# A change to a kernel

A Trainium2 kernel in Tile for eight cores. Each change is traced through the code before it is run; then its result is given, and at the end why.

## The inputs

From the reference program:

~~~python
kernel_name = 'mk_seq_preln_d1_jaxref_r8_f33dcc'
~~~

The reference program's inputs, by name, type and shape, before any split over the cores:

~~~text
L0_attn_X: bfloat16 [1, 2048, 256]
L0_attn_ln_g: bfloat16 [256]
L0_attn_ln_b: bfloat16 [256]
L0_attn_Wq: bfloat16 [256, 256]
L0_attn_bq: bfloat16 [256]
L0_attn_Wk: bfloat16 [256, 256]
L0_attn_bk: bfloat16 [256]
L0_attn_Wv: bfloat16 [256, 256]
L0_attn_bv: bfloat16 [256]
L0_attn_Wo: bfloat16 [256, 256]
L0_attn_bo: bfloat16 [256]
L0_ffn_SU_ug: bfloat16 [256]
L0_ffn_SU_dp: bfloat16 [1024]
L0_ffn_Wscale_ug: bfloat16 [2048]
L0_ffn_Wscale_dp: bfloat16 [256]
L0_ffn_W_up: bfloat16 [1024, 256]
L0_ffn_W_gate: bfloat16 [1024, 256]
L0_ffn_W_down: bfloat16 [256, 1024]
~~~

## The kernel

This version passes the check below.

~~~python
import itertools
import numpy as np
import ml_dtypes
import concourse.bass as bass
from concourse import mybir
dt = mybir.dt
AF = mybir.ActivationFunctionType
ALU = mybir.AluOpType
AX = mybir.AxisListType
BF, F32, I32 = dt.bfloat16, dt.float32, dt.int32
G = [list(range(8))]
NEG = -1.0e9
EPS = 1e-5
MARGIN = 280.0
KEYS = 64
PACE = 220
LMAX = 1e30
def _had(n):
    h = np.array([[1.0]], np.float32)
    while h.shape[0] < n:
        h = np.block([[h, h], [h, -h]])
    return h
def _blk(a):
    return a.reshape(2, 128, 256).transpose(1, 0, 2).reshape(128, 512)
_CW = {}
NC0 = 128 * 3 + 2
def _consts():
    p = np.arange(128)
    tri = np.where(p[:, None] > p[None, :], NEG, 0.0)
    hm = np.zeros((128, 2), np.float32)
    for h in range(2):
        for o in (0, 64):
            hm[o + 16 * h:o + 16 * h + 16, h] = 1.0
            hm[o + 32 + h, h] = 1.0
    half = np.concatenate([np.eye(128)[:, 64 * (r % 2):64 * (r % 2) + 64] for r in range(8)], 1)
    parts = [
        ("ident", np.eye(128)),
        ("tri", tri),
        ("maskq", np.concatenate([tri.T[:, 0:64]] * 2, 1)),
        ("hm", hm),
        ("maskf", tri.T),
        ("H", _blk(_had(256) / 16.0)),
        ("Hp", _had(128)),
        ("Hn", -_had(128)),
        ("half", half),
    ]
    off = 0
    for n, a in parts:
        _CW[n] = (off, off + a.shape[1])
        off += a.shape[1]
    return np.concatenate([a for _, a in parts], 1).astype(np.float32).astype(ml_dtypes.bfloat16)
def input_shard_spec():
    ax = ("core_a", "core_b", "hbm")
    return {
        "L0_attn_Wq": (None, ax),
        "L0_attn_Wk": (None, ax),
        "L0_attn_Wv": (None, ax),
        "L0_attn_bq": (ax,),
        "L0_attn_bk": (ax,),
        "L0_attn_bv": (ax,),
        "L0_ffn_W_up": (ax, None),
        "L0_ffn_W_gate": (ax, None),
        "L0_ffn_W_down": (ax, None),
        "L0_ffn_Wscale_dp": (ax,),
    }
def kernel(tc, ins, outs):
    nc = tc.nc
    V, A, T, P, SY = nc.vector, nc.scalar, nc.tensor, nc.gpsimd, nc.sync
    I = {k.split("_", 1)[1]: v for k, v in ins.items()}
    out = outs[0]
    cdram = nc.inline_tensor(_consts(), name="consts")
    ncw = cdram.shape[1] - 512
    eng = mybir.EngineType
    with (
        tc.tile_pool(name="sb", bufs=1) as sb,
        tc.tile_pool(name="wk", bufs=2) as wk,
        tc.tile_pool(name="pp", bufs=5) as pp,
        tc.tile_pool(name="psS", bufs=2, space=bass.MemoryType.PSUM) as psS,
        tc.tile_pool(name="psA", bufs=1, space=bass.MemoryType.PSUM) as psA,
        tc.tile_pool(name="psM", bufs=3, space=bass.MemoryType.PSUM) as psM,
    ):
        def m(shape, d, name):
            return psM.tile(shape, d, name=name, tag="m")
        def cc(n, a=None, b=None):
            o, e = _CW[n]
            return cst[:, o + (a or 0): (e if b is None else o + b)]
        def gather(dst, src):
            with tc.collective(replica_groups=G, shared_outs=[dst], sems=1) as cl:
                (r,) = cl.sems
                inc = cl.remote_dma_broadcast_einops(dst, src, remote_sem=r, repeat="R p f -> S p R f")
                cl.wait_inc(r, inc, acquire=[dst])
        xs = sb.tile([128, 2, 256], BF, name="xs")
        xr = I["attn_X"][0].rearrange("(c r j) d -> r c j d", c=4, r=8)
        cst = sb.tile([128, ncw], BF, name="cst")
        gb = sb.tile([128, 2, 2], BF, name="gb")
        wraw = sb.tile([128, 3, 2, 32], BF, name="wraw")
        braw = sb.tile([1, 3, 32], BF, name="braw")
        with tc.manual_schedule(engines={eng.SP, eng.Activation}):
            pid = SY.partition_id()
            for t in range(2):
                SY.dma_start(xs[:, t, :], xr[bass.ds(pid, 1), 2 * t:2 * t + 2].rearrange("r c j d -> (r c) j d"))
            A.dma_start(cst[:, 0:NC0], cdram[:, 0:NC0])
            A.dma_start(gb[:, 0, :], I["attn_ln_g"].rearrange("(k p) -> p k", p=128))
            A.dma_start(gb[:, 1, :], I["attn_ln_b"].rearrange("(k p) -> p k", p=128))
            for i, n in ((1, "k"), (0, "q")):
                A.dma_start(wraw[:, i], I[f"attn_W{n}"].rearrange("(k p) c -> p k c", p=128))
            wsu = sb.tile([128, 2, 1], BF, name="wsu")
            wn = sb.tile([128, 2, 256], BF, name="wn")
            wsd = sb.tile([32, 1], BF, name="wsd")
            wd = sb.tile([32, 1024], BF, name="wd")
            su = sb.tile([128, 2], BF, name="su")
            sd = sb.tile([128, 8], BF, name="sd")
            x4 = sb.tile([64, 2, 256], BF, name="x4")
            bob = sb.tile([128, 256], BF, name="bob")
            wo = sb.tile([128, 2, 256], BF, name="wo")
            wqk = sb.tile([128, 2, 128], BF, name="wqk")
            brow = sb.tile([1, 128], BF, name="brow")
            hs = sb.tile([128, 64], BF, name="hs")
            SY.dma_start(wsu[:], I["ffn_Wscale_ug"].rearrange("(g r p) -> p g r", g=2, r=8)[:, :, bass.ds(pid, 1)])
            SY.dma_start(wn[:, 0, :], I["ffn_W_up"][:, :])
            SY.dma_start(wn[:, 1, :], I["ffn_W_gate"][:, :])
            SY.dma_start(wsd[:], I["ffn_Wscale_dp"].rearrange("(p o) -> p o", o=1))
            SY.dma_start(wd[:], I["ffn_W_down"][:, :])
            for i, n in ((1, "k"), (0, "q"), (2, "v")):
                SY.dma_start(braw[:, i, :], I[f"attn_b{n}"].rearrange("(o c) -> o c", o=1))
            SY.dma_start(cst[:, NC0:ncw], cdram[:, NC0:ncw])
            SY.dma_start(wraw[:, 2], I["attn_Wv"].rearrange("(k p) c -> p k c", p=128))
            SY.dma_start(su[:], I["ffn_SU_ug"].rearrange("(k p) -> p k", p=128))
            SY.dma_start(sd[:], I["ffn_SU_dp"].rearrange("(k p) -> p k", p=128))
            SY.dma_start(bob[:], I["attn_bo"].rearrange("(o d) -> o d", o=1).to_broadcast([128, 256]))
            SY.dma_start(x4[:].unsqueeze(1), xr[bass.ds(pid, 1), 2:4].rearrange("r c j d -> j r c d"))
            SY.dma_start(hs[:].unsqueeze(1), cdram[:, ncw:ncw + 512].rearrange("p (r n) -> p r n", r=8)[:, bass.ds(pid, 1), :])
            SY.dma_start(wo[:], I["attn_Wo"].rearrange("(k p) d -> p k d", p=128))
        warm = sb.tile([128, 512], BF, name="warm")
        onesr = sb.tile([1, 128], BF, name="onesr")
        onec = sb.tile([128, 1], BF, name="onec")
        gbf = sb.tile([128, 2, 2], F32, name="gbf")
        bcol = sb.tile([128, 3], F32, name="bcol")
        hmf = sb.tile([128, 2], F32, name="hmf")
        bvb = sb.tile([128, 32], F32, name="bvb")
        nb = sb.tile([128, 2, 256], BF, name="nb")
        xnT = sb.tile([128, 2, 2, 2, 64], BF, name="xnT")
        xa = [sb.tile([128, 8, 2, 64], BF, name=f"xa{c}") for c in range(2)]
        xa23 = sb.tile([128, 8, 2, 2, 64], BF, name="xa23")
        mhalf = sb.tile([128, 1], F32, name="mhalf")
        qT = [sb.tile([128, 512], BF, name=f"qT{c}") for c in range(4)]
        kT = [sb.tile([128, 2, 512], BF, name=f"kT{c}") for c in range(4)]
        va = [sb.tile([128, 4, 2, 32], BF, name=f"va{c}") for c in range(4)]
        cm = [sb.tile([128, 4, 128], BF, name=f"cm{c}") for c in range(4)]
        kz = sb.tile([128, 2, KEYS], BF, name="kz")
        xb01 = sb.tile([128, 256], F32, name="xb01")
        xb = sb.tile([64, 2, 256], F32, name="xb")
        flg = sb.tile([128, 4, 8], F32, name="flg")
        ans = [sb.tile([128, 8, 32], BF, name=f"an{c}") for c in range(4)]
        rcv = [sb.tile([128, 8, 32], BF, name=f"rcv{c}") for c in range(4)]
        fl = sb.tile([128, 2], BF, name="fl")
        flall = sb.tile([128, 8, 2], BF, name="flall")
        wall = sb.tile([128, 8, 768], BF, name="wall")
        oall = {c: sb.tile([128 if c == 0 else 64, 8, 256], BF, name=f"oall{c}") for c in (0, 2)}
        oal = sb.tile([64, 8, 2, 128], BF, name="oal")
        def tok(c, k):
            return xa[c][:, :, k, :] if c < 2 else xa23[:, :, c - 2, k, :]
        def clear(c):
            P.memset(va[c][:], 0.0)
            P.memset(va[c][:, :, :, 16:17], 1.0)
            P.memset(cm[c][:], 0.0)
        mvs = [sb.tile([128, 2], F32, name=f"mv{t}") for t in range(2)]
        rss = [sb.tile([128, 1], F32, name=f"rs{t}") for t in range(2)]
        def stats(t):
            st = wk.tile([128, 6], F32, name="st")
            V.bn_stats(st[:], xs[:, t, :])
            V.bn_aggr(mvs[t][:], st[:])
            ve = wk.tile([128, 1], F32, name="ve")
            V.tensor_scalar(ve[:], mvs[t][:, 1:2], 1.0 + EPS, EPS * EPS, ALU.mult, ALU.add)
            P.tensor_tensor(rss[t][:], ve[:], mhalf[:], ALU.pow)
        def own(t):
            V.tensor_scalar(nb[:, t, :], xs[:, t, :], mvs[t][:, 0:1], rss[t][:], ALU.subtract, ALU.mult)
            if t == 0:
                V.tensor_copy(gbf[:], gb[:])
            pt = m([128, 2, 2, 64], BF, "pt")
            for k in range(2):
                T.transpose(pt[:, k].rearrange("p c n -> p (c n)"), nb[:, t, 128 * k:128 * k + 128], cc("ident"))
            for k in range(2):
                V.tensor_scalar(xnT[:, t, :, k, :], pt[:, k], gbf[:, 0, k:k + 1], gbf[:, 1, k:k + 1], ALU.mult, ALU.add)
            if t == 0:
                with tc.collective(replica_groups=G, shared_outs=[xa[0][:], xa[1][:]], sems=2) as cl:
                    for c in range(2):
                        inc = cl.remote_dma_broadcast_einops(
                            xa[c][:].rearrange("p R k n -> p R (k n)"), xnT[:, 0, c].rearrange("p k n -> p (k n)"),
                            remote_sem=cl.sems[c], repeat="R p f -> S p R f")
                    for c in range(2):
                        cl.wait_inc(cl.sems[c], inc, acquire=[xa[c][:]])
            else:
                gather(xa23[:].rearrange("p R c k n -> p R (c k n)"), xnT[:, 1].rearrange("p c k n -> p (c k n)"))
        def biases():
            pb_ = m([128, 33], F32, "pbias")
            T.matmul(pb_[:, 0:1], lhsT=brow[:], rhs=onesr[:, 0:1], start=True, stop=True)
            T.matmul(pb_[:, 1:33], lhsT=onesr[:], rhs=braw[:, 2, :], start=True, stop=True)
            V.tensor_copy(bcol[:, 0:1], pb_[:, 0:1])
            V.tensor_scalar(bcol[:, 1:3], hmf[:], pb_[:, 0:1], None, ALU.mult)
            V.tensor_copy(bvb[:], pb_[:, 1:33])
        def proj(c):
            p = m([128, 512], F32, "pj")
            for k in range(2):
                T.matmul(p[:], lhsT=wqk[:, k, :], rhs=tok(c, k), start=k == 0, stop=k == 1)
            return p
        def evac_kz(p):
            for h in range(2):
                A.activation(kz[0:64, h], p[64:128, 0:KEYS], AF.Identity, bias=bcol[64:128, 1 + h:2 + h], scale=hmf[64:128, h:h + 1])
        def evac_k(c, p, e=None):
            for h in range(2):
                if e is A:
                    A.activation(kT[c][0:64, h], p[64:128], AF.Identity, bias=bcol[64:128, 1 + h:2 + h], scale=hmf[64:128, h:h + 1])
                else:
                    V.tensor_scalar(kT[c][0:64, h], p[64:128], hmf[64:128, h:h + 1], bcol[64:128, 1 + h:2 + h], ALU.mult, ALU.add)
        def evac_q(c, p):
            V.tensor_scalar(qT[c][:], p[:], bcol[:, 0:1], None, ALU.add)
        def proj_max(c):
            mx = wk.tile([128, 4, 2], F32, name="mx")
            pm = m([128, 4, 2, KEYS], F32, "pm")
            for j in range(4):
                first = c == 0 and j == 0
                T.matmul(pm[:, j], lhsT=qT[c][:, 128 * j:128 * j + 128], rhs=kz[:], start=True, stop=not first)
                if first:
                    T.matmul(pm[:, j].rearrange("p h n -> p (h n)"), lhsT=cc("ident"), rhs=cc("maskq"), start=False, stop=True)
            V.tensor_reduce(mx[:], pm[:], axis=AX.X, op=ALU.max)
            set_shift(c, mx)
        def set_shift(c, mx):
            V.tensor_scalar(cm[c][:, :, 32:34], mx[:], -1.0, -MARGIN, ALU.mult, ALU.add)
        def proj_shift(c, split=False):
            if split:
                ps = psS.tile([128, 4, 128], F32, name="ps0", tag="S")
            else:
                ps = m([128, 4, 128], F32, "ps")
            for j in range(4):
                T.matmul(ps[:, j, :], lhsT=cm[c][:, j, :], rhs=cc("ident"), start=True, stop=True)
            pf = ps[32:64].rearrange("p j n -> p (j n)")
            if split:
                V.tensor_copy(qT[c][32:64, 0:256], pf[:, 0:256])
                A.copy(qT[c][32:64, 256:512], pf[:, 256:512])
            else:
                V.tensor_copy(qT[c][32:64], pf)
        def project(c):
            for k in range(2):
                yield 262, 0
                if k == 0:
                    p = m([128, 512], F32, "pj")
                T.matmul(p[:], lhsT=wqk[:, k, :], rhs=tok(c, k), start=k == 0, stop=k == 1)
            evac_q(c, p)
            yield 270, 1
            proj_max(c)
            yield 270, 2
            proj_shift(c)
            evac_k(c, p)
            yield from values(c)
        def values(c):
            for j in range(4):
                if j % 2 == 0:
                    yield 210, 0
                if j == 0:
                    pv = m([128, 4, 32], F32, "pv")
                for e in range(2):
                    po = pv[64 * e:64 * e + 64, j, :]
                    for k in range(2):
                        T.matmul(po, lhsT=tok(c, k)[:, 2 * j + e, :],
                                 rhs=wraw[:, 2, k, :], start=k == 0, stop=k == 1)
            V.tensor_tensor(va[c][:, :, :, 0:16], pv[:].rearrange("p j (h r) -> p j h r", h=2),
                            bvb[:].rearrange("p (h r) -> p h r", h=2).unsqueeze(1).to_broadcast([128, 4, 2, 16]), ALU.add)
        accs, Ss, prs, done = {}, {}, {}, {}
        def span(c, kb):
            return max(0, 128 * (kb - 4 * c))
        def scores(c, kb):
            kc, kj, q0, diag = kb // 4, kb % 4, span(c, kb), kb == 15
            S = Ss[c, kb] = psS.tile([128, 2, 512], F32, name="S", tag="S")
            for h in range(2):
                T.matmul(S[:, h, q0:512], lhsT=kT[kc][:, h, 128 * kj:128 * kj + 128], rhs=qT[c][:, q0:512],
                         start=True, stop=not diag)
                if diag:
                    T.matmul(S[:, h, q0:q0 + 128], lhsT=cc("ident"), rhs=cc("tri"), start=False, stop=True)
        def exps(c, kb):
            q0 = span(c, kb)
            pr = prs[c, kb] = pp.tile([128, 2, 512], BF, name="pr")
            A.activation(pr[:, :, q0:512], Ss.pop((c, kb))[:, :, q0:512], AF.Exp, scale=0.25)
            if 4 * c <= kb < 15:
                P.affine_select(out=pr[:, :, q0:q0 + 128], in_=pr[:, :, q0:q0 + 128], pattern=[[0, 2], [1, 128]],
                                compare_op=ALU.is_ge, fill=zero, base=0, channel_multiplier=-1)
        def av(c, kb):
            kc, kj = kb // 4, kb % 4
            if kb == 0:
                accs[c] = psA.tile([128, 4, 2, 17], F32, name="acc", tag="acc")
                T.matmul(accs[c][:].rearrange("p j h r -> p (j h r)"), lhsT=warm[:, 0:128], rhs=warm[:, 0:136], start=True, stop=True)
            pr = prs.pop((c, kb))
            for j in range(max(0, kb - 4 * c), 4):
                for h in range(2):
                    T.matmul(accs[c][:, j, h, :], lhsT=pr[:, h, 128 * j:128 * j + 128], rhs=va[kc][:, kj, h, 0:17],
                             start=False, stop=True, skip_group_check=True)
            done[c] = done.get(c, 0) + 1
            if done[c] == 4 * c + 4:
                rl = wk.tile([128, 4, 2], F32, name="rl")
                V.reciprocal(rl[:], accs[c][:, :, :, 16])
                for e in range(2):
                    V.tensor_tensor(ans[c][:].rearrange("p (j e) (h r) -> p j e h r", e=2, h=2)[:, :, e], accs[c][:, :, :, 0:16],
                                    rl[:].unsqueeze(3).to_broadcast([128, 4, 2, 16]), ALU.mult)
                V.tensor_scalar(flg[:, c].rearrange("p (s h) -> p s h", h=2), accs[c][:, :, :, 16], LMAX, None, ALU.is_le)
                send(c)
        def send(c):
            with tc.collective(replica_groups=G, shared_outs=[rcv[c][:]], sems=1) as cl:
                (r,) = cl.sems
                inc = cl.remote_dma_broadcast_einops(rcv[c][:], ans[c][:], remote_sem=r, rearrange="R p S f -> S p R f")
                cl.wait_inc(r, inc, acquire=[rcv[c][:]])
        def own_flags():
            V.tensor_reduce(fl[:, 0:1], flg[:].rearrange("p c s -> p (c s)"), axis=AX.X, op=ALU.min)
            V.tensor_copy(fl[:, 1:2], fl[:, 0:1])
        wsuf = sb.tile([128, 2, 1], F32, name="wsuf")
        suf = sb.tile([128, 2], F32, name="suf")
        wdf = sb.tile([32, 1], F32, name="wdf")
        wsc = sb.tile([128, 2, 256], BF, name="wsc")
        wds = sb.tile([32, 1024], BF, name="wds")
        wT = sb.tile([128, 2, 256], BF, name="wT")
        wdt = sb.tile([128, 8, 32], BF, name="wdt")
        mine = sb.tile([128, 768], BF, name="mine")
        def prep_scale():
            A.copy(wsuf[:], wsu[:])
            for g in range(2):
                A.activation(wsc[:, g, :], wn[:, g, :], AF.Copy, scale=wsuf[:, g, :])
            A.mul(wdf[:], wsd[:], 1.0 / 32)
            A.activation(wds[:], wd[:], AF.Copy, scale=wdf[:])
        def prep_up():
            pw = m([128, 2, 2, 128], BF, "pw")
            for k in range(2):
                for g in range(2):
                    T.transpose(pw[:, k, g, :], wsc[:, g, 128 * k:128 * k + 128], cc("ident"))
            V.tensor_copy(wT[:], pw[:].rearrange("p k g n -> p k (g n)"))
        def prep_down():
            pd = m([128, 8, 32], BF, "pd")
            for j in range(8):
                T.transpose(pd[:, j, :], wds[:, 128 * j:128 * j + 128], cc("ident")[0:32, 0:32])
            V.tensor_copy(wdt[:], pd[:])
        def prep_hup():
            ph1 = m([128, 2, 256], F32, "ph1")
            for k in range(2):
                for j in range(2):
                    T.matmul(ph1[:, k, :], lhsT=cc("H", 256 * j + 128 * k, 256 * j + 128 * k + 128), rhs=wT[:, j, :],
                             start=j == 0, stop=j == 1)
            for k in range(2):
                V.tensor_scalar(mine[:, 256 * k:256 * k + 256], ph1[:, k, :], suf[:, k:k + 1], None, ALU.mult)
        def hdown():
            for lo in range(0, 8, 2):
                yield 300, 0
                if lo == 0:
                    ph = m([128, 8, 32], F32, "ph")
                prep_hdown(ph, lo, lo + 2)
        def prep_hdown(ph, lo, hi):
            h8 = _had(8)
            for i in range(lo, hi):
                for j in range(8):
                    T.matmul(ph[:, i, :], lhsT=cc("Hp" if h8[i, j] > 0 else "Hn"), rhs=wdt[:, j, :],
                             start=j == 0, stop=j == 7)
            if hi == 8:
                V.tensor_tensor(mine[:, 512:768].rearrange("p (i o) -> p i o", i=8), ph[:],
                                sd[:].unsqueeze(2).to_broadcast([128, 8, 32]), ALU.mult)
        def gate_up(dst, c0, lo, hi, u):
            for i in range(lo, hi):
                for k in range(2):
                    T.matmul(dst[:, i - lo, :], lhsT=wall[:, i, 256 * k + c0:256 * k + c0 + 128], rhs=u[:, k, :],
                             start=k == 0, stop=k == 1)
        def down(po, zs, lo, hi):
            for i in range(lo, hi):
                T.matmul(po[:], lhsT=zs[:, i - lo, :], rhs=wall[:, :, 512 + 32 * i:544 + 32 * i], start=i == 0, stop=i == 7)
        def tail(cs, last):
            nt, c = 64 * len(cs), cs[0]
            hot = heat if last else (lambda n: None)
            res = xb01[:] if c == 0 else xb[:, c - 2, :]
            yield 70 * len(cs), 0
            pa = m([128, 2, nt], F32, "pa")
            for k in range(2):
                for e, ce in enumerate(cs):
                    T.matmul(pa[:, k, 64 * e:64 * e + 64], lhsT=rcv[ce][:, 4 * k:4 * k + 4, :].rearrange("p r f -> p (r f)"),
                             rhs=hs[:], start=True, stop=True)
            aT = wk.tile([128, 2, nt], BF, name="aT")
            V.tensor_copy(aT[:], pa[:])
            yield 262, 1
            px = m([nt, 256], F32, "px")
            for k in range(2):
                T.matmul(px[:], lhsT=aT[:, k, :], rhs=wo[:, k, :], start=k == 0, stop=k == 1)
            x2 = wk.tile([nt, 256], F32, name="x2")
            V.tensor_tensor(x2[:], px[:], res, ALU.add)
            st = wk.tile([nt, 6], F32, name="st2")
            V.bn_stats(st[:], x2[:])
            mv = wk.tile([nt, 2], F32, name="mv2")
            V.bn_aggr(mv[:], st[:])
            rs = wk.tile([nt, 1], F32, name="rs2")
            ve = wk.tile([nt, 1], F32, name="ve2")
            V.tensor_scalar(ve[:], mv[:, 1:2], EPS, None, ALU.add)
            yield 0, 2
            P.tensor_tensor(rs[:], ve[:], mhalf[0:nt, :], ALU.pow)
            if last:
                gather(flall[:], fl[:])
            yield 0, 1
            n = wk.tile([nt, 256], BF, name="n")
            V.tensor_scalar(n[:], x2[:], mv[:, 0:1], rs[:], ALU.subtract, ALU.mult)
            yield 70 * len(cs), 1
            hot(6)
            pn = m([128, 2, nt], BF, "pn")
            for k in range(2):
                T.transpose(pn[:, k, :], n[:, 128 * k:128 * k + 128], cc("ident")[0:nt, 0:nt])
            u = wk.tile([128, 2, nt], BF, name="u")
            V.tensor_copy(u[:], pn[:])
            if last:
                pgs = [psS.tile([128, 4, 64], F32, name=f"pgl{f}", tag="S") for f in range(2)]
                pus = [m([128, 4, 64], F32, f"pul{f}") for f in range(2)]
                sil = [wk.tile([128, 4, 64], BF, name=f"sil{f}") for f in range(2)]
                z = [wk.tile([128, 4, 64], BF, name=f"zl{f}") for f in range(2)]
                yield 0, 0
                for f in range(2):
                    gate_up(pgs[f], 128, 4 * f, 4 * f + 4, u)
                    A.activation(sil[f][:], pgs[f][:], AF.Silu)
                for f in range(2):
                    gate_up(pus[f], 0, 4 * f, 4 * f + 4, u)
                yield 0, 0
                for f in range(2):
                    V.tensor_tensor(z[f][:], sil[f][:], pus[f][:], ALU.mult)
                osl = [wk.tile([64, 128], BF, name=f"osl{f}") for f in range(2)]
                pol = [psS.tile([64, 128], F32, name=f"pol{f}", tag="S") for f in range(2)]
                for f in range(2):
                    for i in range(8):
                        T.matmul(pol[f][:], lhsT=z[i // 4][:, i % 4, :], rhs=wall[:, 4 * f:4 * f + 4, 512 + 32 * i:544 + 32 * i],
                                 start=i == 0, stop=i == 7)
                    V.tensor_tensor(osl[f][:], pol[f][:], x2[:, 128 * f:128 * f + 128], ALU.add)
                with tc.collective(replica_groups=G, shared_outs=[oal[:]], sems=2) as cl:
                    for f in range(2):
                        inc = cl.remote_dma_broadcast_einops(oal[:, :, f, :], osl[f][:], remote_sem=cl.sems[f], repeat="R p f -> S p R f")
                    for f in range(2):
                        cl.wait_inc(cl.sems[f], inc, acquire=[oal[:, :, f, :]])
                return
            z = wk.tile([128, 8, nt], BF, name="z")
            R = len(cs)
            w = 8 // R
            for r in range(R):
                i0 = w * r
                yield 270, 1 - r
                pg = m([128, w, nt], F32, "pg")
                gate_up(pg[:, 0:w // 2], 128, i0, i0 + w // 2, u)
                yield 270, 0
                gate_up(pg[:, w // 2:w], 128, i0 + w // 2, i0 + w, u)
                yield 270, 1
                th = wk.tile([128, w, nt], F32, name="th")
                A.activation(th[:], pg[:], AF.Tanh, scale=0.5)
                pup = m([128, w, nt], F32, "pup")
                gate_up(pup[:, 0:w // 2], 0, i0, i0 + w // 2, u)
                yield 270, 0
                z1 = wk.tile([128, w, nt], F32, name="z1")
                V.scalar_tensor_tensor(z1[:], th[:], 1.0, pg[:], ALU.add, ALU.mult)
                gate_up(pup[:, w // 2:w], 0, i0 + w // 2, i0 + w, u)
                yield 0, 1
                V.scalar_tensor_tensor(z[:, i0:i0 + w, :], z1[:], 0.5, pup[:], ALU.mult, ALU.mult)
            for i in range(0, 8, 2):
                yield 262, int(i == 0)
                if i == 0:
                    po = m([nt, 256], F32, "po")
                down(po, z[:, i:i + 2], i, i + 2)
            os_ = wk.tile([nt, 256], BF, name="os")
            V.tensor_tensor(os_[:], po[:], x2[:], ALU.add)
            yield 0, 1
            if c == 3:
                gather(oal[:].rearrange("p r f d -> p r (f d)"), os_[:])
                return
            gather(oall[c][:], os_[:])
            for e, ce in enumerate(cs):
                SY.dma_start(out[0, 512 * ce:512 * ce + 512].rearrange("(r j) d -> j r d", r=8), oall[c][64 * e:64 * e + 64])
        def fallback():
            for c in range(4):
                evac_q(c, proj(c))
                part = wk.tile([128, 4, 2, 4], F32, name="part")
                V.memset(part[:], NEG)
                for j in range(4):
                    for b in range(c + 1):
                        w = 512 if b < c else 128 * (j + 1)
                        for h in range(2):
                            pm = m([128, 512], F32, "pmf")
                            T.matmul(pm[:, 0:w], lhsT=qT[c][:, 128 * j:128 * j + 128], rhs=kT[b][:, h, 0:w],
                                     start=True, stop=b < c)
                            if b == c:
                                T.matmul(pm[:, w - 128:w], lhsT=cc("ident"), rhs=cc("maskf"), start=False, stop=True)
                            V.tensor_reduce(part[:, j, h, b:b + 1], pm[:, 0:w], axis=AX.X, op=ALU.max)
                mx = wk.tile([128, 4, 2], F32, name="mx")
                V.tensor_reduce(mx[:], part[:], axis=AX.X, op=ALU.max)
                set_shift(c, mx)
                proj_shift(c)
            for c in range(4):
                done[c] = 0
                for kb in range(4 * c + 4):
                    scores(c, kb)
                    exps(c, kb)
                    av(c, kb)
                if c:
                    run(tail([0, 1] if c == 1 else [c], False))
        def run(*gs):
            for _ in itertools.chain(*gs):
                pass
        def heat(n):
            w = psA.tile([128, 512], F32, name="heat", tag="acc")
            for _ in range(n):
                T.matmul(w[:], lhsT=warm[:, 0:128], rhs=warm[:], start=True, stop=True)
        zero = P.to_reg(0.0)
        with tc.manual_schedule(engines={eng.PE, eng.Activation, eng.DVE, eng.Pool}):
            V.memset(warm[:], 0.0)
            V.memset(wqk[:], 0.0)
            V.memset(brow[:], 0.0)
            V.memset(brow[:, 96:98], 1.0)
            V.memset(kz[:], 0.0)
            for c in range(2):
                V.memset(kT[c][64:128], 0.0)
            P.memset(mhalf[:], -0.5)
            P.memset(onesr[:], 1.0)
            P.memset(onec[:], 1.0)
            clear(0)
            for c in range(2, 4):
                P.memset(kT[c][64:128], 0.0)
            heat(12)
            stats(0)
            stats(1)
            for i in (1, 0):
                A.copy(wqk[:, :, 64 * i:64 * i + 32], wraw[:, i])
            prep_scale()
            own(0)
            heat(2)
            V.tensor_copy(hmf[:], cc("hm"))
            own(1)
            prep_up()
            for i in (1, 0):
                V.tensor_copy(brow[:, 64 * i:64 * i + 32], braw[:, i, :])
            biases()
            P.tensor_copy(suf[:], su[:])
            clear(1)
            prep_down()
            p0 = proj(0)
            evac_q(0, p0)
            evac_kz(p0)
            proj_max(0)
            evac_k(0, p0, A)
            p1 = proj(1)
            evac_q(1, p1)
            heat(2)
            proj_shift(0, True)
            scores(0, 0)
            run(values(0))
            clear(2)
            clear(3)
            P.tensor_tensor(xb01[:], xs[:, 0, :], bob[:], ALU.add)
            P.tensor_tensor(xb[:], x4[:], bob[0:64].unsqueeze(1).to_broadcast([64, 2, 256]), ALU.add)
            steps = [(c, kb) for c in range(4) for kb in range(4 * c + 4)]
            def unit(f, cost, *a):
                yield cost, 0
                f(*a)
            chains = [
                [0, 0, unit(proj_max, 270, 1)],
                [1, 2, unit(proj_shift, 270, 1)],
                [2, 2, unit(evac_k, 0, 1, p1)],
                [2, 5, values(1)],
                [4, 11, project(2)],
                [4, 12, hdown()],
                [6, 13, unit(prep_hup, 530)],
                [13, 13, unit(gather, 0, wall[:], mine[:])],
                [13, 22, project(3)],
                [16, 33, tail([0, 1], False)],
                [26, 40, tail([2], False)],
            ]
            nxt = {id(g): next(g[2]) for g in chains}
            late = []
            room = 0
            for n, (c, kb) in enumerate(steps):
                if n + 1 < len(steps):
                    scores(*steps[n + 1])
                exps(c, kb)
                for q in [q for q in late if n - q >= (2 if steps[q][1] >= 4 * steps[q][0] or steps[q][1] == 0 else 1)]:
                    av(*steps[q])
                    late.remove(q)
                late.append(n)
                room = min(room, 0) + 0.35 * (512 - span(c, kb)) + PACE
                for g in chains:
                    while nxt[id(g)] is not None and n >= g[0]:
                        cost, gap = nxt[id(g)]
                        if gap:
                            g[0] = max(g[0], n + gap) if g[0] <= n else g[0]
                            nxt[id(g)] = (cost, 0)
                            continue
                        if cost and room < cost / 2 and n < g[1]:
                            break
                        room -= cost
                        nxt[id(g)] = next(g[2], None)
            for q in late:
                av(*steps[q])
            own_flags()
            run(*[g[2] for g in chains])
            t3 = tail([3], True)
            next(t3)
            next(t3)
            next(t3)
            next(t3)
            next(t3)
            next(t3)
            next(t3)
            f1 = wk.tile([128, 1], BF, name="f1")
            V.tensor_reduce(f1[:], flall[:, :, 0], axis=AX.X, op=ALU.min)
            pfl = psA.tile([1, 1], F32, name="pfl", tag="acc")
            T.matmul(pfl[:], lhsT=f1[:], rhs=onec[:], start=True, stop=True)
            fi = wk.tile([1, 1], I32, name="fi")
            V.tensor_scalar(fi[:], pfl[:], 127.5, None, ALU.is_lt)
            run(t3)
        bad = nc.values_load(fi[0:1, 0:1], min_val=0, max_val=1)
        with tc.If(bad > 0):
            fallback()
        SY.dma_start(out[0, 1536:2048].rearrange("(r j) d -> j r d", r=8), oal[:].rearrange("p r f d -> p r (f d)"))
~~~

## The check

Each version is built for the chip and then run in the instruction-level simulator with its race detector on. The run must end, and the outputs must be finite and agree with the reference within bounds. A version can fail by a data race, a semaphore race, a deadlock, NaN or inf, wrong values, a read of memory that it has not written, or a refusal by the build. The simulator fills memory that was never written with NaN and refuses most reads of bytes that still belong to an earlier tile. Tile gives a tile its slot at its first write; tiles of one tag take their slots in the order in which the code first writes them, while other ready work may be reordered; a deadlock over slots is found when the kernel is built.

## Change 1, to the kernel above

~~~diff
--- before.py
+++ after.py
@@ -204,42 +204,58 @@
             for k in range(2):
                 T.matmul(p[:], lhsT=wqk[:, k, :], rhs=tok(c, k), start=k == 0, stop=k == 1)
             return p
-        def evac_kz(p):
+        def evac_k(c, p):
             for h in range(2):
-                A.activation(kz[0:64, h], p[64:128, 0:KEYS], AF.Identity, bias=bcol[64:128, 1 + h:2 + h], scale=hmf[64:128, h:h + 1])
-        def evac_k(c, p, e=None):
-            for h in range(2):
-                if e is A:
-                    A.activation(kT[c][0:64, h], p[64:128], AF.Identity, bias=bcol[64:128, 1 + h:2 + h], scale=hmf[64:128, h:h + 1])
-                else:
-                    V.tensor_scalar(kT[c][0:64, h], p[64:128], hmf[64:128, h:h + 1], bcol[64:128, 1 + h:2 + h], ALU.mult, ALU.add)
+                V.tensor_scalar(kT[c][0:64, h], p[64:128], hmf[64:128, h:h + 1], bcol[64:128, 1 + h:2 + h], ALU.mult, ALU.add)
         def evac_q(c, p):
             V.tensor_scalar(qT[c][:], p[:], bcol[:, 0:1], None, ALU.add)
         def proj_max(c):
             mx = wk.tile([128, 4, 2], F32, name="mx")
             pm = m([128, 4, 2, KEYS], F32, "pm")
             for j in range(4):
-                first = c == 0 and j == 0
-                T.matmul(pm[:, j], lhsT=qT[c][:, 128 * j:128 * j + 128], rhs=kz[:], start=True, stop=not first)
-                if first:
-                    T.matmul(pm[:, j].rearrange("p h n -> p (h n)"), lhsT=cc("ident"), rhs=cc("maskq"), start=False, stop=True)
+                T.matmul(pm[:, j], lhsT=qT[c][:, 128 * j:128 * j + 128], rhs=kz[:], start=True, stop=True)
             V.tensor_reduce(mx[:], pm[:], axis=AX.X, op=ALU.max)
             set_shift(c, mx)
         def set_shift(c, mx):
             V.tensor_scalar(cm[c][:, :, 32:34], mx[:], -1.0, -MARGIN, ALU.mult, ALU.add)
-        def proj_shift(c, split=False):
-            if split:
-                ps = psS.tile([128, 4, 128], F32, name="ps0", tag="S")
-            else:
-                ps = m([128, 4, 128], F32, "ps")
+        def first_chunk():
+            half = [slice(0, 256), slice(256, 512)]
+            p = [m([128, 256], F32, f"p0{e}") for e in range(2)]
+            for e in range(2):
+                for k in range(2):
+                    T.matmul(p[e][:], lhsT=wqk[:, k, :], rhs=xa[0][:, 4 * e:4 * e + 4, k, :], start=k == 0, stop=k == 1)
+            for h in range(2):
+                V.tensor_scalar(kz[0:64, h], p[0][64:128, 0:KEYS], hmf[64:128, h:h + 1], bcol[64:128, 1 + h:2 + h], ALU.mult, ALU.add)
+            V.tensor_scalar(qT[0][:, half[0]], p[0][:], bcol[:, 0:1], None, ALU.add)
+            A.activation(qT[0][:, half[1]], p[1][:], AF.Identity, bias=bcol[:, 0:1])
+            heat(2)
+            pm = psS.tile([128, 2, 2, 256], F32, name="pm0", tag="S")
+            mx = wk.tile([128, 4, 2], F32, name="mx")
+            for j in range(4):
+                o = pm[:, j // 2, 0, 128 * (j % 2):128 * (j % 2) + 128]
+                T.matmul(o, lhsT=qT[0][:, 128 * j:128 * j + 128], rhs=kz[:].rearrange("p h n -> p (h n)"), start=True, stop=j > 0)
+                if j == 0:
+                    T.matmul(o, lhsT=cc("ident"), rhs=cc("maskq"), start=False, stop=True)
+            p1 = proj(1)
+            for e in range(2):
+                V.tensor_reduce(mx[:, 2 * e:2 * e + 2], pm[:, e, 0].rearrange("p (j h n) -> p j h n", j=2, h=2), axis=AX.X, op=ALU.max)
+                V.tensor_scalar(cm[0][:, 2 * e:2 * e + 2, 32:34], mx[:, 2 * e:2 * e + 2], -1.0, -MARGIN, ALU.mult, ALU.add)
+                for h in range(2):
+                    A.activation(kT[0][0:64, h, half[e]], p[e][64:128], AF.Identity, bias=bcol[64:128, 1 + h:2 + h], scale=hmf[64:128, h:h + 1])
+            ps = psS.tile([128, 2, 512], F32, name="ps0", tag="S")
+            for j in range(4):
+                T.matmul(ps[:, j // 2, 128 * (j % 2):128 * (j % 2) + 128], lhsT=cm[0][:, j, :], rhs=cc("ident"), start=True, stop=True)
+            V.tensor_copy(qT[0][32:64, half[0]], ps[32:64, 0, 0:256])
+            A.copy(qT[0][32:64, half[1]], ps[32:64, 1, 0:256])
+            heat(1)
+            evac_q(1, p1)
+            return p1
+        def proj_shift(c):
+            ps = m([128, 4, 128], F32, "ps")
             for j in range(4):
                 T.matmul(ps[:, j, :], lhsT=cm[c][:, j, :], rhs=cc("ident"), start=True, stop=True)
             pf = ps[32:64].rearrange("p j n -> p (j n)")
-            if split:
-                V.tensor_copy(qT[c][32:64, 0:256], pf[:, 0:256])
-                A.copy(qT[c][32:64, 256:512], pf[:, 256:512])
-            else:
-                V.tensor_copy(qT[c][32:64], pf)
+            V.tensor_copy(qT[c][32:64], pf)
         def project(c):
             for k in range(2):
                 yield 262, 0
@@ -247,7 +263,7 @@
                     p = m([128, 512], F32, "pj")
                 T.matmul(p[:], lhsT=wqk[:, k, :], rhs=tok(c, k), start=k == 0, stop=k == 1)
             evac_q(c, p)
-            yield 270, 1
+            yield 270, 2
             proj_max(c)
             yield 270, 2
             proj_shift(c)
@@ -528,21 +544,14 @@
             V.tensor_copy(hmf[:], cc("hm"))
             own(1)
             prep_up()
+            heat(3)
             for i in (1, 0):
                 V.tensor_copy(brow[:, 64 * i:64 * i + 32], braw[:, i, :])
             biases()
             P.tensor_copy(suf[:], su[:])
             clear(1)
             prep_down()
-            p0 = proj(0)
-            evac_q(0, p0)
-            evac_kz(p0)
-            proj_max(0)
-            evac_k(0, p0, A)
-            p1 = proj(1)
-            evac_q(1, p1)
-            heat(2)
-            proj_shift(0, True)
+            p1 = first_chunk()
             scores(0, 0)
             run(values(0))
             clear(2)
@@ -558,13 +567,13 @@
                 [1, 2, unit(proj_shift, 270, 1)],
                 [2, 2, unit(evac_k, 0, 1, p1)],
                 [2, 5, values(1)],
-                [4, 11, project(2)],
-                [4, 12, hdown()],
-                [6, 13, unit(prep_hup, 530)],
+                [3, 8, hdown()],
+                [5, 11, project(2)],
+                [9, 13, unit(prep_hup, 530)],
                 [13, 13, unit(gather, 0, wall[:], mine[:])],
                 [13, 22, project(3)],
-                [16, 33, tail([0, 1], False)],
                 [26, 40, tail([2], False)],
+                [16, 40, tail([0, 1], False)],
             ]
             nxt = {id(g): next(g[2]) for g in chains}
             late = []
~~~

### Trace

1. Hunks in order.
 - Helpers: `evac_kz` is removed. `evac_k` loses its ScalarE branch. `proj_max` loses the `first` mask. `proj_shift` loses `split`.
 - New `first_chunk`: two `m` tiles `p00`/`p01` [128,256], `pm0` and `ps0` in tag `S`, `mx`, two heats on tag `acc`, and writes to `kz`, `qT[0]`, `cm[0]`, `kT[0]`.
 - `project`: the gap after `evac_q` goes from 1 to 2.
 - Prologue: `heat(3)` is added and the chunk 0 calls become `p1 = first_chunk()`.
 - Chains: `hdown` becomes [3,8] ahead of `project(2)` [5,11], `prep_hup` becomes [9,13], and tail [2] stands before tail [0,1], whose deadline is 40.

2. Removed names. `evac_kz` and `evac_k(0, p0, A)` were called only in the replaced prologue. The remaining calls are `evac_k(c, p)` and `unit(evac_k, 0, 1, p1)`, which fit the new signature. `proj_max` now runs only for c = 1, 2, 3, which never took `first`. `heat` is defined before `first_chunk` is called. Closed.

3. Operands of `first_chunk`. `xa[0][:, 4*e:4*e+4, k, :]` is [128,4,64], 256 columns into `p[e]`. `kz[0:64, h]` takes `p[0][64:128, 0:64]`; the 64 keys lie in the first half. `maskq` is 128 wide, as is `o`. `mx[:, 2e:2e+2]` is [128,2,2] from [128,2,2,64]. `hmf`, `bcol`, the zero rows of `kz` and the memset of `cm[0]` are all written earlier. Shapes and initialisation close.

4. PSUM in `first_chunk`. `pm0` is 1024 fp32 per partition, 4 KiB, two banks; `pm[:, e, 0]` starts at each bank. Does the `start=True` of j=1 spoil j=0 in the same bank? The mask matmul of j=0 comes first. The Trainium skill says that such a start clears written bits and not data, so the finished j=0 values stay. `ps0` puts its halves in different banks, so VectorE and ScalarE read separate banks. `p[0]` and `p[1]` are separate padded tiles. Closed.

5. Slots in the prologue. Tag `m` has 3: `p00`, `p01`, `p1`. `pv` of `values(0)` is the fourth, and `p00` is last read by the `kT[0]` evacuation, issued before it. Tag `S` has 2: `pm0`, `ps0`; `scores(0,0)` takes the slot of `pm0` after its reduces, also issued earlier. The heats are touched by PE alone. No cycle.

6. Chain timing. Iteration n first issues `scores(*steps[n + 1])`, and only at its end serves the chains. Chunk 2 starts at step 4+8=12, so `scores(2,0)` is issued at the top of n=11. Does `project(2)` reach `proj_shift(2)` by the end of n=10? The budget per step is 0.35*(512-span)+220: 399.2 full, then 354.4, 309.6, 264.8 on the last three diagonal blocks.
 - n=0: `proj_max(1)`. n=1: `proj_shift(1)`.
 - n=2: 309.6; `evac_k` is free, `values(1)` 210 leaves 99.6; the next 210 needs 105, break.
 - n=3: 264.8; `values(1)` ends at 54.8; `hdown` needs 150, break.
 - n=4: 399.2; `hdown` lo=0 leaves 99.2, break.
 - n=5: lo=2 leaves 99.2; `project(2)` needs 131, break.
 - n=6: lo=4, same. n=7: lo=6 ends `hdown`; 99.2 < 131, break.
 - n=8, step (1,4): 399.2; `project(2)` k=0 leaves 137.2, k=1 passes (137.2 >= 131) and leaves -124.8; `evac_q(2)` runs; `yield 270, 2` sets `g[0]` to 10.
 - n=9: 229.6; `project(2)` is not eligible; `prep_hup` needs 265, break.
 - n=10, step (1,6): 309.6; `proj_max(2)` runs, leaving 39.6; the second `yield 270, 2` sets `g[0]` to 12.
 - n=11: `scores(2,0)` is issued; `project(2)` is still not eligible.
 - n=12: `scores(2,1)` is issued; then `proj_shift(2)`, `evac_k` and `values(2)` run.
 The deadline 11 does not help, because it only overrides the room test; `while ... n >= g[0]` keeps the gap.

7. Does the old chain confirm this reading? With `[4, 11, project(2)]` first, both projection matmuls ran at n=4 (399.2, 137.2, -124.8), gap 1 gave `proj_max(2)` at n=5 (274.4), and gap 2 gave `proj_shift(2)` at n=7, well before n=11. The new order is what moves it.

8. What do `scores(2,0)` and `scores(2,1)` read? `evac_q(2)` has written all 128 rows of `qT[2]` at n=8, so nothing is unwritten. Rows 32 and 33 hold zeros there: `wqk` columns 32..63 are memset to zero and `brow` is zero there. The dependency tracking follows traced order, so the later `proj_shift(2)` write waits for these reads: no race, only an older value.

9. Effect. Key blocks 0 and 1 of chunk 2 give exp(0.25*s). Blocks 2 to 11 give exp(0.25*(s - mx - 280)), a factor e^-70 * e^(-mx/4). All go into one `acc` with one denominator, so for moderate scores the softmax of queries 1024..1535 keeps only keys 0..255. `flg` tests only `<= LMAX`; with an unshifted sum below 1e30 (s below about 276) it passes and `fallback` is not taken. Scores beyond that would overflow or set the flag; the input scale is not printed. The expected result is finite and wrong.

10. Remaining chains. n=11 leaves 264.8, just short of 265 for `prep_hup`. At n=12 `project(2)` finishes, its last values being forced past 11. At n=13 `prep_hup` is forced and the gather of `mine` follows, after `hdown` wrote columns 512:768. `project(3)` runs its matmuls at n=15 and 16, `proj_max` at 18, `proj_shift` at 20, before `scores(3,0)` at n=23. Closed there.

11. Interleaved tails and the 3 `m` slots. At n=26 tail [0,1] holds `pg` and `pup` while tail [2] takes `pa`: three, and `pa` is released by `aT` at once. At n=27 `px` coexists with `pup`. At n=32 to 36 tail [2] holds `pg` and `pup` while tail [0,1] waits before `po`. From n=37 there are two `po`. No fourth tile is written while three are held. The `wk` names need at most two each. `rcv[2]` is sent at n=25, before tail [2] starts at 26. No deadlock.

12. Weighing. The new prologue holds up in shape, bank and slot. The certain fault is the schedule: `proj_shift(2)` comes at n=12, after two score blocks of chunk 2 have read `qT[2]` without its shift, on every core. The forecast is wrong finite values; the lesser doubts are a loose bound, or scores large enough to overflow.

Verdict before the run: it gives wrong values (chance of passing: 6 in 100).

### Result

The version produced NaN or inf.

~~~text
concourse.bass_interp.WorkerFailure: Worker process crashed during simulation: 1 (exit code 1), 2 (exit code 1), 3 (exit code 1), 4 (exit code 1), 5 (exit code 1), 6 (exit code 1), 7 (exit code 1), 8 (exit code 1)
Worker 1 raised bass_rust.NonfiniteError: dt.float32@S_642_set:[[1024, 128], [1, 1024]]_acted has 2 nonfinite elements, 0.00152587890625%
(The other workers' errors are in this exception's `raised`, and on stderr.)
~~~

## Trying a fix

Steps 6, 8 and 9 found it. In `S_642_set`, 1024 by 128 values, 2 of 131072 are nonfinite: likely a chunk 2 block whose unshifted `Exp` overflowed. `proj_shift(2)` must be issued by n=10; serving `project(2)` before `hdown()` does this with the new starts and gaps kept.

~~~diff
--- before.py
+++ after.py
@@ -568,6 +568,6 @@
                 [2, 2, unit(evac_k, 0, 1, p1)],
                 [2, 5, values(1)],
+                [5, 11, project(2)],
                 [3, 8, hdown()],
-                [5, 11, project(2)],
                 [9, 13, unit(prep_hup, 530)],
                 [13, 13, unit(gather, 0, wall[:], mine[:])],
~~~

The projection matmuls now run at n=5, `proj_max(2)` at 7 and `proj_shift(2)` at 9, before `scores(2,0)` at 11; `hdown` ends at 8 and `prep_hup` runs at 12. At n=7 `ph`, `p` and `pm` fill exactly three slots, and the later tails never need a fourth. `proj_shift(3)` comes at 18. The remaining risk is a fault in `first_chunk` that the overflow hid. Chance of passing: 87 in 100.

The patched version passed the check.

The run confirms that serving `project(2)` first removes the nonfinite values and that `first_chunk` hid no second fault that the check catches; the patched version was not run on a chip. The patch cures the fault and gives up only the priority of `hdown()`. Deadline 11 still does not enforce the order: with gap 2 before `proj_shift(2)`, a later retune of costs could bring the fault back.

## Why change 1 failed

The deciding rule comes from the code: a deadline overrides only the room test, so whatever is left behind a gap still waits. `project(2)` standing first with gap 1 protected these lines before. The patch changes the values of no `S` but blocks 0 and 1 of chunk 2, so the tile of the message is one of these.

On a chip, for these inputs, the code recovers through the fallback (not run), so only the checker objects.

The trace in hindsight. Steps 6 to 8 reached the cause, and their budgets recount correctly. Step 9 went wrong: "so for moderate scores the softmax" assumed scores under about 276 and left overflow as a lesser doubt, so step 12 chose finite wrong values.

The printed code spoke against moderate scores. A per-query maximum is subtracted before every exp, `MARGIN = 280.0` allows for a sampled maximum far below the true one, and `LMAX` with `fallback()` exists for overflow. Removing that shift makes the exp itself the first place to test, at s above about 355. The input scale is not printed, so this pointed to inf without proving it.

Step 9 also did not follow its own branch. Once a sum passes `LMAX`, `fallback()` rewrites every output, so large scores would not end as wrong values, whereas the check stops at the first inf on the way. Steps 10 and 11 named no second fault, and the passing run of the patched version showed none. Step 11 misstates one span: `pup` of tail [2] is first written at n=34, and at n=36 tail [0,1] already takes its `po`, after `z` has read that `pup`; its conclusion is unchanged.

To carry over. When a change reorders chains that share a cost budget, or changes their starts, gaps or costs, recount the step at which each softmax shift lands against the step that issues the first scores using it. If the shift is late, test the exp for overflow before forecasting finite wrong values.
